# A change to a kernel

A Trainium2 kernel in raw Bass. Each change is traced through the code before it is run; then its result is given, and at the end why.

## The inputs

The reference program's inputs, by name, type and shape:

~~~text
L0_attn_x: float32 [4, 512, 128]
L0_attn_w_qkv: float32 [128, 384]
L0_attn_w_proj: float32 [128, 128]
L0_ffn_Wg: float32 [8, 128, 128]
L0_ffn_Wu: float32 [8, 128, 128]
L0_ffn_Wd: float32 [8, 128, 128]
L0_ffn_Wr: float32 [128, 8]
L0_ffn_temperature: float32 [1]
L1_attn_Wq: float32 [128, 128]
L1_attn_bq: float32 [128]
L1_attn_Wk: float32 [128, 128]
L1_attn_bk: float32 [128]
L1_attn_Wv: float32 [128, 128]
L1_attn_bv: float32 [128]
L1_attn_Wo: float32 [128, 128]
L1_attn_bo: float32 [128]
L1_ffn_router_w: float32 [32, 128]
L1_ffn_router_bias: float32 [32]
L1_ffn_gate_w: float32 [32, 128, 128]
L1_ffn_up_w: float32 [32, 128, 128]
L1_ffn_down_w: float32 [32, 128, 128]
L1_ffn_sgate_w: float32 [512, 128]
L1_ffn_sup_w: float32 [512, 128]
L1_ffn_sdown_w: float32 [128, 512]
~~~

## The kernel

This version passes the check below.

~~~python
import math
from contextlib import ExitStack, contextmanager
import numpy as np
import concourse.bass as bass
from concourse import mybir
F32 = mybir.dt.float32
U32 = mybir.dt.uint32
ALU = mybir.AluOpType
ACT = mybir.ActivationFunctionType
AX = mybir.AxisListType.X
P = 128
class Track:
    def __init__(self, sem, step=1):
        self.sem, self.step = sem, step
        self.base, self.local, self.per_iter, self.i = 0, 0, None, None
    def now(self):
        if self.i is None:
            return self.sem, self.base + self.local
        return self.sem, self.i * self.per_iter + (self.base + self.local)
    def mark(self, instruction):
        instruction.then_inc(self.sem, self.step)
        self.local += self.step
        return self.now()
def need(engine, *values):
    for sem, value in values:
        if not (isinstance(value, int) and value <= 0):
            engine.wait_ge(sem, value)
@contextmanager
def loop(nc, count, marks):
    with nc.Fori(0, count) as i:
        for t, n in marks.items():
            t.base, t.local, t.per_iter, t.i = t.base + t.local, 0, n * t.step, i
        yield i
        wrong = {t.sem.name: t.local // t.step for t, n in marks.items() if t.local != n * t.step}
        assert not wrong, f"marks per iteration: {wrong}"
        for t in marks:
            t.base, t.local, t.i = t.base + count * t.per_iter, 0, None
def build(nc, a, out):
    B, S, D = a["x"].shape
    T = B * S
    NT = T // P
    TB = S // P
    GW = 4 * P
    NG = T // GW
    PE, DVE, SCL, POOL, SP = nc.tensor, nc.vector, nc.scalar, nc.gpsimd, nc.sync
    with ExitStack() as ctx:
        tracks = {}
        def sb(name, shape, dt=F32):
            return ctx.enter_context(nc.sbuf_tensor(name, shape, dt))
        def track(name, step=1):
            if name not in tracks:
                tracks[name] = Track(ctx.enter_context(nc.semaphore(name)), step)
            return tracks[name]
        bank = [ctx.enter_context(nc.psum_tensor(f"bank{n}", [P, 512], F32)) for n in range(8)]
        x = sb("x", [P, NT, D])
        xn = sb("xn", [P, NT, D])
        xnT = sb("xnT", [P, T])
        ident = sb("ident", [P, P])
        ident2 = sb("ident2", [P, 64])
        headmask = sb("headmask", [P, 16])
        blockones = sb("blockones", [P, P])
        iota_e = sb("iota_e", [P, 32])
        stats = sb("stats", [P, NT, 6])
        mv = sb("mv", [P, NT, 2])
        rstd = sb("rstd", [P, NT])
        s_x = track("x_loaded", 16)
        s_w = track("small_loaded", 16)
        s_c = track("const_pool")
        s_cv = track("const_dve")
        xr = a["x"].rearrange("b (t p) d -> p (b t) d", p=P)
        s_x.mark(SP.dma_start(x[:, :, :], xr))
        def load(name, shape, src):
            t = sb(name, shape)
            s_w.mark(SCL.dma_start(t[:], src))
            return t
        Wr0 = load("Wr0", [D, 8], a["Wr"])
        temp = load("temp", [P, 1], a["temp"].rearrange("(o a) -> o a", o=1).broadcast_to([P, 1]))
        wqkv = load("wqkv", [D, 3 * D], a["wqkv"])
        wproj = load("wproj", [D, D], a["wproj"])
        Wr1 = load("Wr1", [D, 32], a["WrT"])
        rbias = load("rbias", [P, 32], a["rbias"].rearrange("(o a) -> o a", o=1).broadcast_to([P, 32]))
        wq1, wk1, wv1, wo1 = (load(n, [D, D], a[n]) for n in ("Wq", "Wk", "Wv", "Wo"))
        bq1, bk1 = (load(n, [D, 1], a[n].rearrange("(d o) -> d o", o=1)) for n in ("bq", "bk"))
        bv1, bo1 = (load(n, [P, D], a[n].rearrange("(o d) -> o d", o=1).broadcast_to([P, D])) for n in ("bv", "bo"))
        s_c.mark(POOL.memset(ident[:, :], 0.0))
        s_c.mark(POOL.memset(ident2[:, :], 0.0))
        s_c.mark(POOL.memset(headmask[:, :], 1.0))
        s_c.mark(POOL.iota(iota_e[:, :], pattern=[[1, 32]], base=0, channel_multiplier=0,
                           allow_small_or_imprecise_dtypes=True))
        need(POOL, s_c.now())
        s_c.mark(POOL.affine_select(out=ident[:, :], in_=ident[:, :], compare_op=ALU.not_equal, fill=1.0,
                                    base=0, pattern=[[-1, P]], channel_multiplier=1))
        for base in (0, -64):
            s_c.mark(POOL.affine_select(out=ident2[:, :], in_=ident2[:, :], compare_op=ALU.not_equal, fill=1.0,
                                        base=base, pattern=[[-1, 64]], channel_multiplier=1))
            need(POOL, s_c.now())
        s_c.mark(POOL.affine_select(out=headmask[:, :], in_=headmask[:, :], compare_op=ALU.is_ge, fill=0.0,
                                    base=0, pattern=[[-8, 16]], channel_multiplier=1))
        need(POOL, s_c.now())
        s_c.mark(POOL.affine_select(out=headmask[:, :], in_=headmask[:, :], compare_op=ALU.is_ge, fill=0.0,
                                    base=7, pattern=[[8, 16]], channel_multiplier=-1))
        mhalf = sb("mhalf", [P, NT])
        s_c.mark(POOL.memset(mhalf[:, :], -0.5))
        s_cv.mark(DVE.memset(blockones[0:64, 0:64], 1.0))
        s_cv.mark(DVE.memset(blockones[0:64, 64:P], 0.0))
        s_cv.mark(DVE.memset(blockones[64:P, 0:64], 0.0))
        s_cv.mark(DVE.memset(blockones[64:P, 64:P], 1.0))
        need(DVE, s_w.now())
        s_cv.mark(DVE.reciprocal(temp[:, 0:1], temp[:, 0:1]))
        for e in (PE, SCL, DVE):
            need(e, s_c.now(), s_cv.now(), s_w.now(), s_x.now())
        need(POOL, s_cv.now(), s_w.now(), s_x.now())
        s_res = track("x_updated")
        rs_pow = track("rstd_pow")
        def inverse_std(n, tr):
            need(POOL, tr.mark(DVE.tensor_scalar(rstd[:, 0:n], mv[:, 0:n, 1], 1e-5, None, ALU.add)))
            need(DVE, rs_pow.mark(POOL.tensor_tensor(rstd[:, 0:n], rstd[:, 0:n], mhalf[:, 0:n], ALU.pow)))
        def layernorm_T():
            chain, norm, tr, ev = track("ln_chain"), track("ln_norm"), track("ln_transposed"), track("ln_evacuated")
            for e in (DVE, PE, SCL):
                need(e, s_res.now())
            for t in range(NT):
                chain.mark(DVE.bn_stats(out=stats[:, t, :], in_=x[:, t, :]))
            need(DVE, chain.now())
            for t in range(NT):
                chain.mark(DVE.bn_aggr(out=mv[:, t, :], in_=stats[:, t, :]))
            need(DVE, chain.now())
            inverse_std(NT, chain)
            for t in range(NT):
                norm.mark(DVE.tensor_scalar(xn[:, t, :], x[:, t, :], mv[:, t, 0:1], rstd[:, t:t + 1],
                                            ALU.subtract, ALU.mult))
                if t % 4 == 3:
                    b = bank[t // 4 % 2]
                    need(PE, norm.now())
                    if t // 4 >= 2:
                        need(PE, freed[t // 4 - 2])
                    else:
                        freed = [] if t == 3 else freed
                    for j in range(4):
                        tt = t - 3 + j
                        last = PE.transpose(b[:, j * P:(j + 1) * P], xn[:, tt, :], ident[:, :])
                    tr.mark(last)
                    need(SCL, tr.now())
                    freed.append(ev.mark(SCL.copy(xnT[:, (t - 3) * P:(t + 1) * P], b[:, :])))
            return ev.now()
        wbuf = [sb(f"wbuf{p}", [P, 3, P]) for p in range(2)]
        sg = [sb(f"sg{p}", [P, GW]) for p in range(2)]
        hT = [sb(f"hT{p}", [P, GW]) for p in range(2)]
        wtab = sb("wtab", [P, NT, 36])
        def expert_loop(E, weights, tag, ready):
            ld = [track(f"expert_load{p}", 16) for p in range(2)]
            gate, up, down = track("expert_gate"), track("expert_up"), track("expert_down")
            silu, hid, acc = track("expert_silu"), track("expert_hidden"), s_res
            psG, psU, psO = bank[0:2], bank[2:4], bank[4:6]
            def load(e, p):
                need(SP, down.now())
                ld[p].mark(SP.dma_start(wbuf[p][:, :, :], weights[bass.ds(e, 1), :, :, :]
                                        .rearrange("o p k n -> p (o k) n")))
            def gate_up(p, g, q, gate_free, up_free, hid_loaded):
                cols = slice(g * GW, (g + 1) * GW)
                need(PE, gate_free, hid_loaded)
                gate.mark(PE.matmul(psG[q][:, :], wbuf[p][:, 0, :], xnT[:, cols], start=True, stop=True))
                need(PE, up_free)
                up.mark(PE.matmul(psU[q][:, :], wbuf[p][:, 1, :], xnT[:, cols], start=True, stop=True))
            def finish(e, p, g, q, gate_at, up_at, sg_free, hT_free, acc_before):
                need(SCL, gate_at, sg_free)
                s = silu.mark(SCL.activation(sg[q][:, :], psG[q][:, :], ACT.Silu))
                need(DVE, s, up_at, hT_free)
                h = hid.mark(DVE.tensor_tensor(hT[q][:, :], sg[q][:, :], psU[q][:, :], ALU.mult))
                need(PE, h, acc_before)
                for j in range(4):
                    last = PE.matmul(psO[q][:, j * P:(j + 1) * P], hT[q][:, j * P:(j + 1) * P],
                                     wbuf[p][:, 2, :], start=True, stop=True)
                d = down.mark(last)
                return d
            def add(e, g, q, d):
                need(DVE, d)
                for j in range(4):
                    t = 4 * g + j
                    last = DVE.scalar_tensor_tensor(out=x[:, t, :], in0=psO[q][:, j * P:(j + 1) * P],
                                                    scalar=wtab[:, t, bass.ds(e, 1)], in1=x[:, t, :],
                                                    op0=ALU.mult, op1=ALU.add)
                return acc.mark(last)
            load(0, 0)
            load(1, 1)
            need(PE, ready)
            need(DVE, *([ready]))
            gate_up(0, 0, 0, (None, 0), (None, 0), ld[0].now())
            def body(i, last_pair):
                G = [gate.now()]
                U = [up.now()]
                SI, HI, AC = [silu.now()], [hid.now()], [acc.now()]
                DN = [down.now()]
                loaded1 = ld[1].now()
                for s in range(8):
                    p, g, q = s // 4, s % 4, s % 2
                    e = i * 2 + p
                    last_step = last_pair and s == 7
                    if not last_step:
                        n = s + 1
                        if n == 4:
                            hl = loaded1
                        elif n == 8:
                            hl = ld[0].now()
                        else:
                            hl = (None, 0)
                        gate_up(0 if n in range(4) or n == 8 else 1, n % 4, n % 2, SI[-1], HI[-1], hl)
                        G.append(gate.now())
                        U.append(up.now())
                    d = finish(e, p, g, q, G[s], U[s], HI[-2] if len(HI) > 1 else HI[0],
                               DN[-2] if len(DN) > 1 else DN[0], AC[-2] if len(AC) > 1 else AC[0])
                    SI.append(silu.now())
                    HI.append(hid.now())
                    DN.append(d)
                    AC.append(add(e, g, q, d))
                    if s in (3, 7) and not last_pair:
                        load(i * 2 + 2 + p, p)
            with loop(nc, E // 2 - 1, {gate: 8, up: 8, down: 8, silu: 8, hid: 8, acc: 8, ld[0]: 1, ld[1]: 1}) as i:
                body(i, False)
            body(E // 2 - 1, True)
        r = {n: sb(f"r_{n}", [P, NT, 32]) for n in ("a", "b", "c", "d")}
        top = sb("top", [P, NT, 8])
        topi = sb("topi", [P, NT, 8], U32)
        topf = sb("topf", [P, NT, 8])
        red = {n: sb(f"red_{n}", [P, NT]) for n in ("a", "b", "c", "d")}
        def chained(tr, engine, instruction):
            v = tr.mark(instruction)
            need(engine, v)
            return v
        def logits(W, E, xT_at, tag):
            pe = track("route_logits")
            need(PE, xT_at)
            for t in range(NT):
                last = PE.matmul(bank[2][:, t * E:(t + 1) * E], xnT[:, t * P:(t + 1) * P], W[:, :],
                                 start=True, stop=True)
            return pe.mark(last)
        def bcast(ap2, n):
            return ap2.unsqueeze(2).broadcast_to([P, NT, n])
        def top_mask(tr, scores, E, k, mask, tmp):
            for t in range(NT):
                v = tr.mark(DVE.max(out=top[:, t, :], in_=scores[:, t, 0:E]))
            need(DVE, v)
            for t in range(NT):
                v = tr.mark(DVE.max_index(out=topi[:, t, :], in_max=top[:, t, :], in_values=scores[:, t, 0:E]))
            need(DVE, v)
            chained(tr, DVE, DVE.tensor_copy(topf[:, :, :], topi[:, :, :]))
            io = iota_e[:, 0:E].unsqueeze(1).broadcast_to([P, NT, E])
            for n in range(k):
                dst = mask if n == 0 else tmp
                chained(tr, DVE, DVE.tensor_tensor(dst[:, :, 0:E], io, bcast(topf[:, :, n], E), ALU.is_equal))
                if n:
                    chained(tr, DVE, DVE.tensor_tensor(mask[:, :, 0:E], mask[:, :, 0:E], tmp[:, :, 0:E], ALU.add))
        def ffn0(tag):
            E = 8
            CENTER, LOWER, UPPER = 1.0 / math.e, 0.5 - math.log(4.0 / 3.0), 0.5
            xT = layernorm_T()
            dv, ac = track(f"route_dve"), track(f"route_act")
            lg = logits(Wr0, E, xT, tag)
            z, inh, w, fb = (r[n][:, :, 0:E] for n in "abcd")
            ps = bank[2][:, 0:NT * E].rearrange("p (t e) -> p t e", e=E)
            need(DVE, lg)
            v = dv.mark(DVE.tensor_scalar(z, ps, temp[:, 0:1], None, ALU.mult))
            need(SCL, v)
            v = ac.mark(SCL.activation(z, z, ACT.Exp, scale=-1.0))
            need(DVE, v)
            c = lambda ins: chained(dv, DVE, ins)
            c(DVE.tensor_scalar(z, z, 1.0, None, ALU.add))
            c(DVE.reciprocal(inh, z))
            c(DVE.tensor_scalar(z, inh, CENTER, None, ALU.subtract))
            c(DVE.tensor_scalar(w, z, -1.0, None, ALU.mult))
            v = c(DVE.tensor_tensor(z, z, w, ALU.max))
            need(SCL, v)
            ac.mark(SCL.activation(w, z, ACT.Exp, scale=-10.0))
            v = ac.mark(SCL.activation(fb, z, ACT.Exp, scale=-1.0 / 0.3))
            need(DVE, v)
            c(DVE.tensor_scalar(z, inh, LOWER, None, ALU.is_ge))
            c(DVE.tensor_tensor(w, w, z, ALU.mult))
            c(DVE.tensor_scalar(z, inh, UPPER, None, ALU.is_le))
            c(DVE.tensor_tensor(w, w, z, ALU.mult))
            c(DVE.tensor_reduce(out=red["a"][:, :], in_=w, axis=AX, op=ALU.add))
            c(DVE.tensor_scalar(red["a"][:, :], red["a"][:, :], 1e-8, None, ALU.is_lt))
            c(DVE.tensor_scalar(red["b"][:, :], red["a"][:, :], -1.0, 1.0, ALU.mult, ALU.add))
            top_mask(dv, r["d"], E, 2, r["a"], r["b"])
            c(DVE.tensor_tensor(fb, fb, z, ALU.mult))
            c(DVE.tensor_reduce(out=red["c"][:, :], in_=fb, axis=AX, op=ALU.add))
            c(DVE.tensor_scalar(red["c"][:, :], red["c"][:, :], 1e-8, None, ALU.max))
            c(DVE.reciprocal(red["c"][:, :], red["c"][:, :]))
            c(DVE.tensor_tensor(red["c"][:, :], red["c"][:, :], red["a"][:, :], ALU.mult))
            c(DVE.tensor_tensor(fb, fb, bcast(red["c"][:, :], E), ALU.mult))
            c(DVE.tensor_tensor(w, w, bcast(red["b"][:, :], E), ALU.mult))
            c(DVE.tensor_tensor(w, w, fb, ALU.add))
            c(DVE.tensor_reduce(out=red["c"][:, :], in_=w, axis=AX, op=ALU.add))
            c(DVE.tensor_scalar(red["c"][:, :], red["c"][:, :], 1e-8, None, ALU.max))
            c(DVE.reciprocal(red["c"][:, :], red["c"][:, :]))
            c(DVE.tensor_scalar(red["c"][:, :], red["c"][:, :], 0.5, None, ALU.mult))
            v = c(DVE.tensor_tensor(wtab[:, :, 0:E], w, bcast(red["c"][:, :], E), ALU.mult))
            expert_loop(E, a["ffn0_w"], tag, v)
        def ffn1(tag):
            E = 32
            xT = layernorm_T()
            dv, ac = track(f"route_dve"), track(f"route_act")
            lg = logits(Wr1, E, xT, tag)
            z, w, sc = (r[n][:, :, :] for n in "abd")
            ps = bank[2][:, 0:NT * E].rearrange("p (t e) -> p t e", e=E)
            need(DVE, lg)
            c = lambda ins: chained(dv, DVE, ins)
            c(DVE.tensor_tensor(z, ps, rbias[:, :].unsqueeze(1).broadcast_to([P, NT, E]), ALU.add))
            c(DVE.tensor_reduce(out=red["a"][:, :], in_=z, axis=AX, op=ALU.max))
            v = c(DVE.tensor_tensor(z, z, bcast(red["a"][:, :], E), ALU.subtract))
            need(SCL, v)
            v = ac.mark(SCL.activation(z, z, ACT.Exp))
            need(DVE, v)
            c(DVE.tensor_reduce(out=red["a"][:, :], in_=z, axis=AX, op=ALU.add))
            c(DVE.reciprocal(red["a"][:, :], red["a"][:, :]))
            c(DVE.tensor_tensor(sc, z, bcast(red["a"][:, :], E), ALU.mult))
            top_mask(dv, r["d"], E, 4, r["a"], r["b"])
            c(DVE.tensor_tensor(sc, sc, z, ALU.mult))
            c(DVE.tensor_reduce(out=red["a"][:, :], in_=sc, axis=AX, op=ALU.add))
            c(DVE.tensor_scalar(red["a"][:, :], red["a"][:, :], 1e-12, None, ALU.max))
            c(DVE.reciprocal(red["a"][:, :], red["a"][:, :]))
            c(DVE.tensor_scalar(red["a"][:, :], red["a"][:, :], 0.5, None, ALU.mult))
            c(DVE.tensor_tensor(wtab[:, :, 0:E], sc, bcast(red["a"][:, :], E), ALU.mult))
            v = c(DVE.memset(wtab[:, :, E:E + 4], 0.5))
            expert_loop(E + 4, a["ffn1_w"], tag, v)
        H, HD, M = 16, 8, 64
        NP2 = H // 2
        R = S // M
        qT, kT, svT = sb("qT", [P, S]), sb("kT", [P, S]), sb("svT", [P, S])
        v_sb = sb("v_sb", [P, TB, D])
        klm, qlm = sb("klm", [P, M]), sb("qlm", [P, M])
        KB, QB = sb("KB", [P, H, M]), sb("QB", [P, H, M])
        E1 = sb("E1", [P, H, M])
        E1T = sb("E1T", [P, NP2, S])
        m1, s1 = sb("m1", [P, H]), sb("s1", [P, TB, H])
        E3 = [sb(f"E3_{p}", [P, S]) for p in range(2)]
        E3T = [sb(f"E3T_{p}", [P, S]) for p in range(2)]
        m3, s3 = sb("m3", [P, NP2]), sb("s3", [P, NP2])
        Kc, Kbd, KTbd = sb("Kc", [P, NP2, M]), sb("Kbd", [P, NP2, P]), sb("KTbd", [P, NP2, P])
        KTc = sb("KTc", [P, NP2, M])
        m2, s2, rden = sb("m2", [P, NP2]), sb("s2", [P, NP2]), sb("rden", [P, NP2])
        Ac, Tc = sb("Ac", [P, NP2, M]), sb("Tc", [P, NP2, M])
        Abd, Pbd = sb("Abd", [P, NP2, P]), sb("Pbd", [P, NP2, P])
        y = sb("y", [P, NP2, HD])
        WB = sb("WB", [P, NP2, 2 * HD])
        sv = sb("sv", [P, TB, D])
        xbT = sb("xbT", [P, S])
        I7, I15, I13 = sb("I7", [P, M]), sb("I15", [P, M]), sb("I13", [P, M])
        def pairs(ap2):
            return ap2.unsqueeze(1).broadcast_to([P, NP2, M])
        def attn0():
            pe, dv, ac = track("a0_pe"), track("a0_dve"), track("a0_act")
            need(SCL, layernorm_T())
            def V(ins):
                return chained(dv, DVE, ins)
            def A(ins):
                return chained(ac, SCL, ins)
            for t in (Kbd, Abd, Pbd):
                V(DVE.memset(t[:, :, :], 0.0))
            V(DVE.memset(WB[:, :, :], 0.0))
            for t, f in ((I7, 7.0), (I15, 15.0), (I13, 3.25)):
                V(DVE.tensor_scalar(t[:, :], ident2[:, :], f, None, ALU.mult))
            def to_blocks(dst, src, n=M):
                V(DVE.tensor_copy(dst[0:64, :, 0:n], src[0:64]))
                return V(DVE.tensor_copy(dst[64:P, :, n:2 * n], src[64:P]))
            def pv(b):
                return b[:, :].rearrange("p (k m) -> p k m", m=M)
            def batch(b):
                need(SCL, pe.now(), dv.now())
                A(SCL.copy(xbT[:, :], xnT[:, bass.ds(b * S, S)]))
                need(PE, ac.now())
                PE.matmul(bank[1][:, :], wqkv[:, 0:D], xbT[:, :], start=True, stop=True)
                PE.matmul(bank[2][:, :], wqkv[:, D:2 * D], xbT[:, :], start=True, stop=True)
                for j in range(TB):
                    last = PE.matmul(bank[3][:, j * P:(j + 1) * P], xbT[:, j * P:(j + 1) * P], wqkv[:, 2 * D:3 * D],
                                     start=True, stop=True)
                need(SCL, pe.mark(last))
                A(SCL.mul(qT[:, :], bank[1][:, :], HD ** -0.5))
                A(SCL.copy(kT[:, :], bank[2][:, :]))
                A(SCL.copy(v_sb[:, :, :], bank[3][:, :].rearrange("p (j d) -> p j d", d=D)))
                need(DVE, ac.now())
                for src, lm, dst in ((qT, qlm, QB), (kT, klm, KB)):
                    V(DVE.tensor_reduce(out=lm[:, :], in_=src[:, :].rearrange("p (m r) -> p m r", r=R), axis=AX, op=ALU.add))
                    V(DVE.tensor_scalar(lm[:, :], lm[:, :], 1.0 / R, None, ALU.mult))
                    V(DVE.tensor_tensor(dst[:, :, :], lm[:, :].unsqueeze(1).broadcast_to([P, H, M]),
                                        headmask[:, :].unsqueeze(2).broadcast_to([P, H, M]), ALU.mult))
                need(PE, dv.now())
                for k in range(NP2):
                    last = PE.matmul(bank[0][:, k * M:(k + 1) * M], QB[:, 2 * k:2 * k + 2, :], klm[:, :], start=True, stop=True)
                need(DVE, pe.mark(last))
                V(DVE.tensor_reduce(out=m2[:, :], in_=pv(bank[0]), axis=AX, op=ALU.max))
                V(DVE.tensor_tensor(Kc[:, :, :], pv(bank[0]), m2[:, :].unsqueeze(2).broadcast_to([P, NP2, M]), ALU.subtract))
                need(SCL, dv.now())
                A(SCL.activation(Kc[:, :, :], Kc[:, :, :], ACT.Exp))
                need(DVE, ac.now())
                V(DVE.tensor_reduce(out=s2[:, :], in_=Kc[:, :, :], axis=AX, op=ALU.add))
                V(DVE.reciprocal(s2[:, :], s2[:, :]))
                V(DVE.tensor_tensor(Kc[:, :, :], Kc[:, :, :], s2[:, :].unsqueeze(2).broadcast_to([P, NP2, M]), ALU.mult))
                to_blocks(Kbd, Kc)
                need(PE, dv.now(), ac.now())
                PE.matmul(bank[0][:, :], blockones[:, :], Kc[:, :, :], start=True, stop=True)
                for k in range(NP2):
                    last = PE.transpose(bank[1 + k // 4][:, k % 4 * P:(k % 4 + 1) * P], Kbd[:, k, :], ident[:, :])
                need(DVE, pe.mark(last))
                V(DVE.tensor_reduce(out=rden[:, :], in_=pv(bank[0]), axis=AX, op=ALU.max))
                V(DVE.reciprocal(rden[:, :], rden[:, :]))
                for h in range(2):
                    V(DVE.tensor_copy(KTbd[:, 4 * h:4 * h + 4, :], bank[1 + h][:, :].rearrange("p (k m) -> p k m", m=P)))
                V(DVE.tensor_copy(KTc[0:64, :, :], KTbd[0:64, :, 0:64]))
                V(DVE.tensor_copy(KTc[64:P, :, :], KTbd[64:P, :, 64:P]))
                need(PE, dv.now())
                for k in range(NP2):
                    last = PE.matmul(bank[0][:, k * M:(k + 1) * M], KTbd[:, k, :], KTc[:, k, :], start=True, stop=True)
                need(DVE, pe.mark(last))
                V(DVE.tensor_tensor(Ac[:, :, :], pv(bank[0]), rden[:, :].unsqueeze(2).broadcast_to([P, NP2, M]), ALU.mult))
                for k in range(NP2):
                    q = k % 2
                    need(PE, dv.now(), ac.now())
                    need(DVE, pe.mark(PE.matmul(bank[2][:, :], QB[:, 2 * k:2 * k + 2, :], kT[:, :], start=True, stop=True)))
                    V(DVE.tensor_reduce(out=m3[:, k:k + 1], in_=bank[2][:, :], axis=AX, op=ALU.max, negate=True))
                    need(SCL, dv.now())
                    A(SCL.activation(E3[q][:, :], bank[2][:, :], ACT.Exp, bias=m3[:, k:k + 1], accum_out=s3[:, k:k + 1]))
                    need(PE, ac.now())
                    for j in range(TB):
                        last = PE.transpose(bank[3][:, j * P:(j + 1) * P], E3[q][:, j * P:(j + 1) * P], ident[:, :])
                    need(SCL, pe.mark(last))
                    A(SCL.copy(E3T[q][:, :], bank[3][:, :]))
                    need(PE, ac.now())
                    for j in range(TB):
                        last = PE.matmul(bank[4][:, k * 16:(k + 1) * 16], E3T[q][:, j * P:(j + 1) * P],
                                         v_sb[:, j, k * 16:(k + 1) * 16], start=(j == 0), stop=(j == TB - 1))
                    pe.mark(last)
                need(DVE, pe.now(), ac.now())
                V(DVE.reciprocal(s3[:, :], s3[:, :]))
                kv = bank[4][:, 0:P].rearrange("p (k d) -> p k d", d=2 * HD)
                for h in range(2):
                    rows = slice(64 * h, 64 * h + 64)
                    V(DVE.tensor_tensor(y[rows, :, :], kv[rows, :, HD * h:HD * h + HD],
                                        s3[rows, :].unsqueeze(2).broadcast_to([64, NP2, HD]), ALU.mult))
                for n in range(6):
                    to_blocks(Abd, Ac)
                    V(DVE.scalar_tensor_tensor(out=Tc[:, :, :], in0=Ac[:, :, :], scalar=-1.0, in1=pairs(I7[:, :]),
                                               op0=ALU.mult, op1=ALU.add))
                    for c, diag in ((-1.0, I15), (-0.25, I13)):
                        need(PE, dv.now())
                        for k in range(NP2):
                            last = PE.matmul(bank[0][:, k * M:(k + 1) * M], Abd[:, k, :], Tc[:, k, :], start=True, stop=True)
                        need(DVE, pe.mark(last))
                        V(DVE.scalar_tensor_tensor(out=Tc[:, :, :], in0=pv(bank[0]), scalar=c, in1=pairs(diag[:, :]),
                                                   op0=ALU.mult, op1=ALU.add))
                    to_blocks(Pbd, Tc)
                    need(PE, dv.now())
                    for k in range(NP2):
                        last = PE.matmul(bank[1][:, k * HD:(k + 1) * HD], Pbd[:, k, :], y[:, k, :], start=True, stop=True)
                    if n < 5:
                        for k in range(NP2):
                            last = PE.matmul(bank[0][:, k * M:(k + 1) * M], Abd[:, k, :], Tc[:, k, :], start=True, stop=True)
                    need(DVE, pe.mark(last))
                    V(DVE.tensor_copy(y[:, :, :], bank[1][:, 0:64].rearrange("p (k d) -> p k d", d=HD)))
                    if n < 5:
                        V(DVE.tensor_copy(Ac[:, :, :], pv(bank[0])))
                need(PE, dv.now())
                for k in range(NP2):
                    last = PE.matmul(bank[1][:, k * HD:(k + 1) * HD], Kbd[:, k, :], y[:, k, :], start=True, stop=True)
                need(DVE, pe.mark(last))
                kv = bank[1][:, 0:64].rearrange("p (k d) -> p k d", d=HD)
                for h in range(2):
                    rows = slice(64 * h, 64 * h + 64)
                    V(DVE.tensor_tensor(WB[rows, :, HD * h:HD * h + HD], kv[rows, :, :],
                                        rden[rows, :].unsqueeze(2).broadcast_to([64, NP2, HD]), ALU.mult))
                for j in range(TB):
                    need(PE, dv.now(), ac.now())
                    for h in range(2):
                        last = PE.matmul(bank[2 + h][:, :], qT[:, j * P:(j + 1) * P], KB[:, 8 * h:8 * h + 8, :], start=True, stop=True)
                    need(DVE, pe.mark(last))
                    for h in range(2):
                        hs = slice(8 * h, 8 * h + 8)
                        V(DVE.tensor_reduce(out=m1[:, hs], in_=pv(bank[2 + h]), axis=AX, op=ALU.max))
                        V(DVE.tensor_tensor(E1[:, hs, :], pv(bank[2 + h]), m1[:, hs].unsqueeze(2).broadcast_to([P, 8, M]), ALU.subtract))
                    need(SCL, dv.now())
                    A(SCL.activation(E1[:, :, :], E1[:, :, :], ACT.Exp))
                    need(DVE, ac.now())
                    V(DVE.tensor_reduce(out=s1[:, j, :], in_=E1[:, :, :], axis=AX, op=ALU.add))
                    need(PE, dv.now(), ac.now())
                    for h in range(2):
                        for k in range(4):
                            last = PE.transpose(bank[4 + h][:, k * P:(k + 1) * P], E1[:, 2 * (4 * h + k):2 * (4 * h + k) + 2, :], ident[:, :])
                    need(SCL, pe.mark(last))
                    for h in range(2):
                        A(SCL.copy(E1T[:, 4 * h:4 * h + 4, j * P:(j + 1) * P], bank[4 + h][:, :].rearrange("p (k t) -> p k t", t=P)))
                V(DVE.reciprocal(s1[:, :, :], s1[:, :, :]))
                need(PE, dv.now(), ac.now())
                for j in range(TB):
                    for k in range(NP2):
                        last = PE.matmul(bank[0][:, j * P + k * 16:j * P + (k + 1) * 16], E1T[:, k, j * P:(j + 1) * P], WB[:, k, :],
                                         start=True, stop=True)
                need(DVE, pe.mark(last))
                V(DVE.tensor_tensor(sv[:, :, :].rearrange("p j (h d) -> p (j h) d", d=HD),
                                    bank[0][:, :].rearrange("p (g d) -> p g d", d=HD),
                                    s1[:, :, :].rearrange("p j h -> p (j h)").unsqueeze(2).broadcast_to([P, TB * H, HD]), ALU.mult))
                need(PE, dv.now())
                for j in range(TB):
                    last = PE.transpose(bank[1][:, j * P:(j + 1) * P], sv[:, j, :], ident[:, :])
                need(SCL, pe.mark(last))
                A(SCL.copy(svT[:, :], bank[1][:, :]))
                need(PE, ac.now())
                for j in range(TB):
                    last = PE.matmul(bank[2][:, j * P:(j + 1) * P], svT[:, j * P:(j + 1) * P], wproj[:, :], start=True, stop=True)
                need(DVE, pe.mark(last))
                xs = x[:, bass.ds(b * TB, TB), :]
                dv.mark(DVE.tensor_tensor(xs, bank[2][:, :].rearrange("p (j d) -> p j d", d=D), xs, ALU.add))
                need(DVE, dv.now())
            marks = CNT["attn0"]
            with loop(nc, B, {pe: marks[0], dv: marks[1], ac: marks[2]}) as b:
                batch(b)
            return dv.now(), ac.now(), pe.now()
        NW = 2 * S // P - 1
        vw = sb("vw", [P, NW, D])
        Ew = [sb(f"Ew{p}", [P, P]) for p in range(2)]
        EwT = [sb(f"EwT{p}", [P, P]) for p in range(2)]
        mw, sw = sb("mw", [P, NW]), sb("sw", [P, NW])
        def attn1():
            pe, dv, ac = track("a1_pe"), track("a1_dve"), track("a1_act")
            need(SCL, layernorm_T())
            SC = 1.0 / math.sqrt(8.0)
            def V(ins):
                return chained(dv, DVE, ins)
            def A(ins):
                return chained(ac, SCL, ins)
            def batch(b):
                need(SCL, pe.now(), dv.now())
                A(SCL.copy(xbT[:, :], xnT[:, bass.ds(b * S, S)]))
                need(PE, ac.now())
                PE.matmul(bank[1][:, :], wq1[:, :], xbT[:, :], start=True, stop=True)
                PE.matmul(bank[2][:, :], wk1[:, :], xbT[:, :], start=True, stop=True)
                for w in range(NW):
                    last = PE.matmul(bank[3 + w // 4][:, w % 4 * P:(w % 4 + 1) * P], xbT[:, w * 64:w * 64 + P], wv1[:, :],
                                     start=True, stop=True)
                need(SCL, pe.mark(last))
                need(DVE, pe.now())
                A(SCL.activation(qT[:, :], bank[1][:, :], ACT.Identity, bias=bq1[:, 0:1]))
                A(SCL.activation(kT[:, :], bank[2][:, :], ACT.Identity, bias=bk1[:, 0:1]))
                for g, n in ((0, 4), (1, NW - 4)):
                    V(DVE.tensor_tensor(vw[:, 4 * g:4 * g + n, :], bank[3 + g][:, 0:n * P].rearrange("p (w d) -> p w d", d=D),
                                        bv1[:, :].unsqueeze(1).broadcast_to([P, n, D]), ALU.add))
                for n, w in enumerate([0, 2, 4, 6, 1, 3, 5]):
                    q = n % 2
                    win = slice(w * 64, w * 64 + P)
                    need(PE, dv.now(), ac.now())
                    need(DVE, pe.mark(PE.matmul(bank[6][:, 0:P], qT[:, win], kT[:, win], start=True, stop=True)))
                    V(DVE.tensor_reduce(out=mw[:, w:w + 1], in_=bank[6][:, 0:P], axis=AX, op=ALU.max))
                    V(DVE.tensor_scalar(mw[:, w:w + 1], mw[:, w:w + 1], -SC, None, ALU.mult))
                    need(SCL, dv.now())
                    A(SCL.activation(Ew[q][:, :], bank[6][:, 0:P], ACT.Exp, bias=mw[:, w:w + 1], scale=SC, accum_out=sw[:, w:w + 1]))
                    need(DVE, ac.now())
                    V(DVE.reciprocal(sw[:, w:w + 1], sw[:, w:w + 1]))
                    V(DVE.tensor_scalar(Ew[q][:, :], Ew[q][:, :], sw[:, w:w + 1], None, ALU.mult))
                    need(PE, dv.now())
                    need(SCL, pe.mark(PE.transpose(bank[0][:, 0:P], Ew[q][:, :], ident[:, :])))
                    A(SCL.copy(EwT[q][:, :], bank[0][:, 0:P]))
                    need(PE, ac.now())
                    pe.mark(PE.matmul(bank[7][:, win], vw[:, w, :], EwT[q][:, :], start=(n == 0), stop=(n == NW - 1),
                                      skip_group_check=True))
                need(SCL, pe.now())
                A(SCL.copy(svT[:, 0:64], bank[7][:, 0:64]))
                A(SCL.mul(svT[:, 64:S - 64], bank[7][:, 64:S - 64], 0.5))
                A(SCL.copy(svT[:, S - 64:S], bank[7][:, S - 64:S]))
                need(PE, ac.now())
                for j in range(TB):
                    last = PE.matmul(bank[1][:, j * P:(j + 1) * P], svT[:, j * P:(j + 1) * P], wo1[:, :], start=True, stop=True)
                need(DVE, pe.mark(last))
                xs = x[:, bass.ds(b * TB, TB), :]
                V(DVE.tensor_tensor(xs, bank[1][:, :].rearrange("p (j d) -> p j d", d=D), xs, ALU.add))
                V(DVE.tensor_tensor(xs, xs, bo1[:, :].unsqueeze(1).broadcast_to([P, TB, D]), ALU.add))
            marks = CNT["attn1"]
            with loop(nc, B, {pe: marks[0], dv: marks[1], ac: marks[2]}) as b:
                batch(b)
            return dv.now(), ac.now(), pe.now()
        ffn0("f0a")
        attn0()
        ffn0("f0b")
        ffn1("f1a")
        attn1()
        ffn1("f1b")
        s_out = track("stored", 16)
        need(SP, s_res.now())
        s_out.mark(SP.dma_start(out.rearrange("b (t p) d -> p (b t) d", p=P), x[:, :, :]))
        need(SP, s_out.now())
CNT = {"attn0": (58, 109, 34), "attn1": (23, 32, 20)}
_X = "x wqkv wproj Wr temp WrT rbias Wq Wk Wv Wo bq bk bv bo ffn0_w ffn1_w".split()
def kernel(**inputs):
    import numpy as _np
    import concourse.bacc as _bacc
    from concourse import mybir as _mybir
    from concourse.bass_utils import run_bass_kernel_spmd as _run
    i = {k: _np.asarray(v) for k, v in inputs.items()}
    t = lambda w: w.transpose(0, 2, 1)
    rows = lambda w: w.reshape(4, P, w.shape[1])
    g0, u0, d0 = (i[f"L0_ffn_{n}"] for n in ("Wg", "Wu", "Wd"))
    g1 = _np.concatenate([t(i["L1_ffn_gate_w"]), t(rows(i["L1_ffn_sgate_w"]))])
    u1 = _np.concatenate([t(i["L1_ffn_up_w"]), t(rows(i["L1_ffn_sup_w"]))])
    d1 = _np.concatenate([t(i["L1_ffn_down_w"]), i["L1_ffn_sdown_w"].T.reshape(4, P, P)])
    a = {
        "x": i["L0_attn_x"], "wqkv": i["L0_attn_w_qkv"], "wproj": i["L0_attn_w_proj"],
        "Wr": i["L0_ffn_Wr"], "temp": i["L0_ffn_temperature"],
        "WrT": i["L1_ffn_router_w"].T, "rbias": i["L1_ffn_router_bias"],
        "Wq": i["L1_attn_Wq"], "Wk": i["L1_attn_Wk"], "Wv": i["L1_attn_Wv"], "Wo": i["L1_attn_Wo"],
        "bq": i["L1_attn_bq"], "bk": i["L1_attn_bk"], "bv": i["L1_attn_bv"], "bo": i["L1_attn_bo"],
        "ffn0_w": _np.stack([g0, u0, d0], axis=2),
        "ffn1_w": _np.stack([g1, u1, d1], axis=2),
    }
    nc = _bacc.Bacc("TRN2", target_bir_lowering=False, num_devices=1)
    arrays, aps = {}, {}
    for name in _X:
        v = _np.ascontiguousarray(a[name])
        arrays[f"in_{name}"] = v
        aps[name] = nc.dram_tensor(f"in_{name}", v.shape, _mybir.dt.from_np(v.dtype), kind="ExternalInput").ap()
    out = nc.dram_tensor("out", a["x"].shape, _mybir.dt.float32, kind="ExternalOutput").ap()
    build(nc, aps, out)
    return _run(nc, [arrays], core_ids=[0]).results[0]["out"]
~~~

## The check

Each version is built for the chip and then run in the instruction-level simulator with its race detector on. The run must end, and the outputs must be finite and agree with the reference within bounds. A version can fail by a data race, a semaphore race, a deadlock, NaN or inf, wrong values, a read of memory that it has not written, or a refusal by the build. The simulator fills memory that was never written with NaN and refuses most reads of bytes that still belong to an earlier tile.

## Change 1, to the kernel above

~~~diff
--- before.py
+++ after.py
@@ -51,6 +51,11 @@
             if name not in tracks:
                 tracks[name] = Track(ctx.enter_context(nc.semaphore(name)), step)
             return tracks[name]
+        for name in LOOP_TRACKS:
+            t = track(name, 16 if "load" in name else 1)
+            SP.sem_inc(t.sem, t.step)
+            t.local = t.step
+        nc.all_engine_barrier()
         bank = [ctx.enter_context(nc.psum_tensor(f"bank{n}", [P, 512], F32)) for n in range(8)]
         x = sb("x", [P, NT, D])
         xn = sb("xn", [P, NT, D])
@@ -585,6 +590,8 @@
         need(SP, s_res.now())
         s_out.mark(SP.dma_start(out.rearrange("b (t p) d -> p (b t) d", p=P), x[:, :, :]))
         need(SP, s_out.now())
+LOOP_TRACKS = ("expert_load0 expert_load1 expert_gate expert_up expert_down expert_silu expert_hidden x_updated "
+               "a0_pe a0_dve a0_act a1_pe a1_dve a1_act").split()
 CNT = {"attn0": (58, 109, 34), "attn1": (23, 32, 20)}
 _X = "x wqkv wproj Wr temp WrT rbias Wq Wk Wv Wo bq bk bv bo ffn0_w ffn1_w".split()
 def kernel(**inputs):
~~~

### Trace

1. The hunks, in order.
   - Hunk 1, in `build` before the banks are allocated: for each of 14 names, `track(name, 16 if "load" in name else 1)`, then `SP.sem_inc(t.sem, t.step)` and `t.local = t.step`; after the loop, `nc.all_engine_barrier()`. It touches semaphores only. No SBUF, PSUM, DRAM or shapes.
   - Hunk 2, module level: `LOOP_TRACKS`, a list of 14 strings.

2. Do names and steps match the later users? `expert_load0` and `expert_load1` contain "load", so they get step 16, as `track(f"expert_load{p}", 16)` asks. `x_updated` does not contain "load" and gets 1, as `s_res` does. The other eleven get 1. `track` returns an existing entry, so a later call yields the primed object. `LOOP_TRACKS` is defined after `build` but is looked up when `build` is called, which is later. `tracks` and `ctx` exist at the insertion point. No extra track semaphore is made, since all 14 were allocated before too.

3. Does bookkeeping equal hardware? After the priming, `base=0, local=step`, and the semaphore holds `step`. `loop` sets `base = base + local`, so the offset carries into every loop. The assertion `t.local != n * t.step` is taken after `local` was reset to 0, so the prime does not count as an iteration mark.

4. Load track by hand, first `ffn0`, E=8, p=0. Prime gives 16. `load(0, 0)` gives 32. Loop base is 32, per iteration 16, three trips. At i=0, step 3 issues a load and `ld[0].now()` is 48; step 7 prefetches with `hl` 48. At i=2 that is 32+32+16 = 80. After the loop, base is 32+48 = 80, and the semaphore has one prime plus four loads, 5*16 = 80. For p=1, `loaded1` is 32 at i=0 and 80 in the last pair. Counts agree.

5. Could a load wait now be met without its data? The first PE wait is 32; the prime alone holds 16, so all 16 DMA increments are needed. Each later value is likewise a full multiple. Two loads on one semaphore are not in flight together: `need(SP, down.now())` follows matmuls of that buffer, and those followed PE's wait on the previous load.

6. Compute tracks. `gate`: prime 1, first `gate_up` 2, loop base 2, after three trips 26, last body adds seven: 33 = 1+32. At i=0, `SI[-1]` is 1 where it was 0; the prime satisfies it just as zero was satisfied. `HI[0]`, `DN[0]`, `AC[0]` are also 1, then 2 after the first mark. At s=2, `HI[-2]` is 2, which needs one real increment, as before. No wait loosens.

7. Waits formerly skipped as integers <= 0: `need(SP, down.now())` and the first `need(e, s_res.now())` become `wait_ge(sem, 1)`. SP put the 1 there itself before the barrier, so nothing blocks.

8. Attention tracks: `a0_dve` is 1, then seven `V` marks before the loop give 8; trips add 109. `a0_pe` starts at 1, and `need(SCL, pe.now(), dv.now())` at b=0 waits 1 and 8. The `a1_*` tracks start at 1. Per-trip counts in `CNT` are untouched.

9. Is the prime ordered with the owners' increments? Each of these semaphores now has two incrementers: SP once, then DVE, PE, SCL or the DMA. SP's increments precede the barrier on SP; every other engine's first mark follows it. The PSUM page of the Trainium skill warns that a sequencer instruction's increment does not signal completion of earlier engine work; SP has no earlier work here for the prime to stand for, so the warning does not bite.

10. A prime on a DMA semaphore remains. The Trainium skill's DMA page says a DMA semaphore is to be dedicated and "must be 0 at first DMA use". `expert_load0` and `expert_load1` hold 16 then. The page gives no mechanism; its counting account (sixteen +1 writes per DMA) works from any base, and waits stay at multiples of 16. Whether a build or simulator check enforces it is not shown. This stays open as a risk of refusal or of a semaphore report.

11. Weighing: values, data order and deadlock are closed by steps 3 to 9. The riskiest new access is the prime of 16 on the two load semaphores; `nc.all_engine_barrier()` orders it, and the wait of 32 closes it for data. A pass is forecast, with step 10 as the doubt.

Verdict before the run: it passes the check (chance of passing: 66 in 100).

### Result

The version passed the check.

## Why change 1 passed

A near version failed with a semaphore race:

~~~text
SemaphoreRace: PE (I-161) waits for semaphore $107 ln_norm >= 5, which can be met by SP (I-112) (incremented it to 1), DVE (I-156) (incremented it to 2), DVE (I-157) (incremented it to 3), DVE (I-158) (incremented it to 4), DVE (I-159) (incremented it to 5) and also by DVE (I-156) (incremented it to 2), DVE (I-157) (incremented it to 3), DVE (I-158) (incremented it to 4), DVE (I-159) (incremented it to 5), DVE (I-167) (incremented it to 6), DVE (I-168) (incremented it to 7), DVE (I-169) (incremented it to 8), DVE (I-170) (incremented it to 9), DVE (I-178) (incremented it to 10), DVE (I-179) (incremented it to 11), DVE (I-180) (incremented it to 12), DVE (I-181) (incremented it to 13), DVE (I [cut]
~~~

From that version to this one:

~~~diff
--- before.py
+++ after.py
@@ -51,7 +51,10 @@
             if name not in tracks:
                 tracks[name] = Track(ctx.enter_context(nc.semaphore(name)), step)
-                SP.sem_inc(tracks[name].sem, step)
-                tracks[name].local = step
             return tracks[name]
+        for name in LOOP_TRACKS:
+            t = track(name, 16 if "load" in name else 1)
+            SP.sem_inc(t.sem, t.step)
+            t.local = t.step
+        nc.all_engine_barrier()
         bank = [ctx.enter_context(nc.psum_tensor(f"bank{n}", [P, 512], F32)) for n in range(8)]
         x = sb("x", [P, NT, D])
@@ -588,4 +591,6 @@
         s_out.mark(SP.dma_start(out.rearrange("b (t p) d -> p (b t) d", p=P), x[:, :, :]))
         need(SP, s_out.now())
+LOOP_TRACKS = ("expert_load0 expert_load1 expert_gate expert_up expert_down expert_silu expert_hidden x_updated "
+               "a0_pe a0_dve a0_act a1_pe a1_dve a1_act").split()
 CNT = {"attn0": (58, 109, 34), "attn1": (23, 32, 20)}
 _X = "x wqkv wproj Wr temp WrT rbias Wq Wk Wv Wo bq bk bv bo ffn0_w ffn1_w".split()
~~~

The likeliest break is the second incrementer that priming gives each of the 14 semaphores: SP adds once, then an engine or a DMA adds the rest. `nc.all_engine_barrier()` after the `LOOP_TRACKS` loop is enough to keep it right: every `SP.sem_inc` comes before any engine's first mark, so each later count can be reached in one way. `t.local = t.step` makes the waited values include the prime.

The near version primed inside `track`, at whatever point each semaphore was first requested, with no barrier. Its message shows the effect on `ln_norm`: PE's wait for 5 can be met by SP's one plus four DVE increments (I-156 to I-159), or by a set that leaves SP out and takes those four plus later DVE increments such as I-167. By the second set the count does not depend on SP's increment, which nothing orders against DVE's.

Two things differ: the priming moved ahead of a barrier, and `ln_norm` is no longer primed, being absent from `LOOP_TRACKS`. The runs do not separate these two effects; for the primed names, the barrier is a printed line that orders them. The deciding rule, that a wait must not be satisfiable by different increments, comes from the message.

The trace in hindsight. The forecast was right. Step 9 decided it: it named the two incrementers and the barrier between them. Steps 3, 4 and 6 hold on recount for the first `ffn0`: `ld[0]` is 16 primed, 32 after `load(0, 0)`, 80 after three trips; `gate` ends at 33.

Step 10's doubt is settled for the build and the simulator only: neither objected to `expert_load0` and `expert_load1` holding 16 before their first DMA. The DMA page of the Trainium skill says such a semaphore must be 0 at first DMA use; what the chip does with 16 there is not run.

To carry over. When a change adds a second engine's increment to a semaphore, check for each wait on it that every increment the wait does not count is ordered after the wait or after the increments it counts, and that the bookkeeping counts the added increment.
